# A change to a kernel

A Trainium2 kernel in raw Bass. Each change is traced through the code before it is run; then its result is given, and at the end why.

## The inputs

From the reference program:

~~~python
kernel_name = 'mk_gnn_preln_d2_gnn_r16_b816f7'
~~~

The reference program's inputs, by name, type and shape:

~~~text
x: float32 [6250, 128]
src: int32 [206250]
dst: int32 [206250]
L0_gnn_W_enc: float32 [128, 128]
L0_gnn_b_enc: float32 [128]
L0_gnn_msg_W1: float32 [2, 128, 256]
L0_gnn_msg_b1: float32 [2, 128]
L0_gnn_msg_W2: float32 [2, 128, 128]
L0_gnn_msg_b2: float32 [2, 128]
L0_gnn_upd_W: float32 [2, 128, 256]
L0_gnn_upd_b: float32 [2, 128]
L0_gnn_ln_g: float32 [2, 128]
L0_gnn_ln_b: float32 [2, 128]
L0_gnn_W_out: float32 [128, 128]
L0_gnn_b_out: float32 [128]
L1_gnn_Wl: float32 [3, 128, 128]
L1_gnn_bl: float32 [3, 128]
L1_gnn_Wr: float32 [3, 128, 128]
~~~

## The kernel

This version passes the check below. Parts that the changes do not touch are left out, as marked.

~~~python
from contextlib import ExitStack
import concourse.bass as bass
from concourse import mybir
F32 = mybir.dt.float32
BF16 = mybir.dt.bfloat16
F16 = mybir.dt.float16
I32 = mybir.dt.int32
U8 = mybir.dt.uint8
F32R = mybir.dt.float32r
ALU = mybir.AluOpType
ACT = mybir.ActivationFunctionType
AX = mybir.AxisListType.X
N = 6250
E = 206250
D = 128
P = 125
NT = N // P
ET = E // P
PAIRS = ET // 2
L0 = 2
# ... lines 21 to 24 left out
CP = 2
CROW = CP * D
TOP = 14
LP = 2
STACKED = 96
W = D + 1
CELL = 128
GROUP = 4
PAIRED = NT // 2
# ... lines 34 to 40 left out
BEGIN = [sum(MARKED[:n]) for n in range(BATCH + 1)]
KEPT = 25
KEPT_BUFFERS = 4
CHUNKS = 2 * NT // KEPT
WIDE = 112
SAMPLE = 33
RG = 4
RK = 10
COLS = RG * RK
BOTH = 2 * COLS
SORTS = NT // 2
# ... lines 52 to 54 left out
GW = 32
# ... lines 56 to 58 left out
SPARE_J = 3
BAND = GW // 2
# ... lines 61 to 63 left out
SPAN = [3, 4]
# ... lines 65 to 107 left out
def build(nc, x, src, dst, W_enc, b_enc, msg_W1, msg_b1, msg_W2, msg_b2, upd_W, upd_b, ln_g, ln_b,
          W_out, b_out, Wl, bl, Wr, out):
    with ExitStack() as ctx:
        def sb(name, shape, dt=F32):
            return ctx.enter_context(nc.sbuf_tensor(name, shape, dt))
        def sem(name):
            return ctx.enter_context(nc.semaphore(name))
        table_dram = [nc.dram_tensor(f"table_{n}", [N, CROW], F16, kind="Internal").ap() for n in "ab"]
        sums_dram = [nc.dram_tensor(f"sums_{u}", [N + P, W], F32, kind="Internal").ap() for u in range(2)]
        rows_dram = nc.dram_tensor("rows_of_h", [N, LP * D], F16, kind="Internal").ap()
        nodes_dram = nc.dram_tensor("nodes_of_h", [N, D], F32, kind="Internal").ap()
        far_dram = nc.dram_tensor("rows_far", [N, CROW], F16, kind="Internal").ap()
        cells_dram = nc.dram_tensor("cells_kept", [PAIRED, 128, 2 * NT * 126], F16, kind="Internal").ap()
        slots_dram = [nc.dram_tensor(f"slots_turned_{n}", [NT + 2, KS, RG * CELL], dt, kind="Internal").ap() for n, dt in (("from", F16), ("to", U8))]
        regroup_dram = nc.dram_tensor("slots_regrouped", [128, 2, RG, NT * KS], BF16, kind="Internal").ap()
        stack_dram = nc.dram_tensor("rows_stacked", [RG * GW, NT, CROW], F16, kind="Internal").ap()
# ... lines 124 to 130 left out
        half = NT * ROW // 2
        tabf = sb("tabf", [128, 2 * half])
        TAB = tabf[0:P, :].bitcast(BF16).rearrange("p (n t c d) -> p n t c d", n=2, t=NT, c=PARTS)
        TABQ = tabf[:, 0:NT * 2 * D].bitcast(F16).rearrange("p (n t e) -> p n t e", n=2, t=NT)
        TABH = tabf[0:P, 0:NT * 2 * D].bitcast(F16).rearrange("p (n t c d) -> p n t c d", n=2, t=NT, c=CP)
        TABL = tabf[0:P, 0:NT * LP * D // 2].bitcast(F16).rearrange("p (t c d) -> p t c d", t=NT, c=LP)
# ... lines 137 to 151 left out
        before = sb("before", [P, P])
# ... lines 153 to 168 left out
        reachi = sb("reachi", [128, 2, L1], I32)
# ... lines 170 to 172 left out
        ident_h = sb("ident_h", [128, 128], F16)
# ... lines 174 to 176 left out
        col1 = sb("col1", [128, 128], BF16)
        row1 = sb("row1", [128, 1])
        band = sb("band", [128, BOTH], BF16)
        in_band = sb("in_band", [128, 1])
        tilec = sb("tilec", [128, 2, NT + 2])
        junk = sb("junk", [P, 1])
        zrow = sb("zrow", [P, W])
# ... lines 184 to 190 stand in the diff
        ovone = sb("ovone", [128, 2, 126], F16)
        lo = sb("lo", [1, RG * (NT + 2)])
        loi = sb("loi", [1, RG * (NT + 2)], I32)
        placed = sb("placed", [128, 2])
# ... lines 195 to 200 stand in the diff
        KEPT_AT = 4 * 128
        assert KEPT_AT + KEPT_BUFFERS * kept_words <= arena_words and CHUNKS % KEPT_BUFFERS == 0
        def carver(memory, words):
            at = [0]
            def carve(shape, dt=F32):
                n = 1
                for k in shape[1:]:
                    n *= k
                size = (n + 1) // 2 if dt in (BF16, F16) else n
                a = memory[0:shape[0], at[0]:at[0] + size]
                at[0] += size
                assert at[0] <= words, (at[0], words)
                if dt != F32:
                    a = a.bitcast(dt)[:, 0:n]
                dims = " ".join(f"d{k}" for k in range(1, len(shape)))
                return a.rearrange(f"p ({dims}) -> p {dims}", **{f"d{k}": shape[k] for k in range(1, len(shape))})
            return carve
        carve = carver(tabf[:, 0:(NW + L0) * D], (NW + L0) * D)
# ... lines 219 to 225 left out
        scalei = lifted.bitcast(I32)
        carve = carver(arena, STAGE_WORDS)
        hT = carve([128, 2, 2, 128])
        carve = carver(arena, STAGE_WORDS)
# ... lines 230 to 233 left out
        carve = carver(arena, arena_words)
        srci = carve([P, ET], I32)
        dsti = carve([P, ET], I32)
        sidx = carve([P, 2], I32)
        didx = carve([P, 2], I32)
        widx = carve([P, 2], I32)
        dcol = carve([P, 2])
        drep = carve([P, 2, P])
        same = carve([P, 2, P])
        earlier = carve([P, 2, P])
        nearl = carve([P, 2])
        wsel = carve([P, 2, 2])
        rows = carve([P, 2, 2, CP, D], F16)
        part = carve([P, 2, 2, D])
        msum = carve([P, 2, W])
# ... lines 249 to 263 stand in the diff
            slist[1][n] = [carve([128, 4 * RG * CELL], F16), carve([CP * GW, RG * CELL]).bitcast(U8)]
        carve = carver(arena, arena_words)
        oneE = carve([128, MARKS, max(MARKED) * GROUP, 2, 126], BF16)
        cells = carve([128, RING, GROUP, 126], F16)
        curS2 = carve([128, 2 * NT, 2, 2], BF16)
        kept = [arena[:, KEPT_AT + n * kept_words:KEPT_AT + (n + 1) * kept_words].bitcast(F16) for n in range(KEPT_BUFFERS)]
        carve = carver(Hf, NT * D)
        one_cell = carve([128, 2, COLS, NT], BF16)
        payload = carve([128, BOTH, PAY], BF16)
        one_slot1 = carve([128, COLS, CELL], BF16)
        carve = carver(AGGf, NT * W)
        one_slot0 = carve([128, COLS, CELL], BF16)
# ... lines 276 to 279 left out
        carve = carver(tabf[:, (NW + L0) * D:half], half - (NW + L0) * D)
        from_slots = carve([128, RG, NT, KS], BF16)
        ovint = carve([128, RG, PAIRED], I32)
        squares_lin = carve([128, 2 * L1, D])
        bias2_lin = carve([1, 2, D])
        carve = carver(Hf, NT * D)
        dstl = carve([P, ET], I32)
        samp = carve([P, NT])
        carve = carver(AGGf, NT * W)
        less = carve([P, NT, RG * (NT + 2)], BF16)
        carve = carver(arena, arena_words)
        win = carve([128, 2, BOTH], I32)
# ... lines 292 to 307 left out
        first = carve([128, 2, 3, BOTH])
# ... lines 309 to 323 left out
        counti = carve([128, 128], I32)
        rowi = carve([128, 1], I32)
        tilei = carve([128, 2, NT + 2], I32)
        junki = carve([P, 1], I32)
        STb = carve([TURNED, 2, 2, CELL], F16)
        STu = carve([128, 2, CELL // 2], F32).bitcast(U8).rearrange("p v (u e) -> p v u e", u=2)[:, :, :, 0:CELL]
# ... lines 330 to 421 left out
        o_move = sem("sort_slots_regrouped")
# ... lines 423 to 427 left out
        o_ST = sem("sort_turned_copied")
        o_store = [sem(f"sort_slots_stored{u}") for u in range(2)]
# ... lines 430 to 435 left out
        f_cur = [sem(f"cells_tile_rows_copied{n}") for n in range(2)]
        f_one = sem("cells_count_column_set")
        f_toN = sem("cells_node_onehots_ready")
        f_toE = sem("cells_slot_onehots_ready")
        f_gat = sem("cells_rows_gathered")
        f_msg = sem("cells_messages_ready")
        f_sca = sem("cells_messages_summed")
        f_add = [sem(f"cells_part_added{n}") for n in range(2)]
        f_ovi = sem("cells_overflow_index_copied")
# ... lines 445 to 448 left out
        l_ovi = sem("linear_overflow_index_copied")
        l_ovr = sem("linear_overflow_rows_gathered")
# ... lines 451 to 473 left out
        def hold(eng, name, s, value):
            eng.wait_ge(s, value)
            eng.sem_inc(gate[name], 1)
# ... lines 477 to 482 left out
        def edge_sp(sp, k, miss):
            with sp.If(miss < 1):
                cells_sp(sp, k) if k < L0 else linear_sp(sp, k - L0)
            with sp.If(miss > 0):
                general_sp(sp, k)
                if k == L0 + L1 - 1:
                    sp.wait_ge(s_agg, L0 + L1)
                    for b in range(1, NB_LOOPS):
                        store_result(sp, slice((b - 1) * TB, b * TB))
# ... lines 492 to 521 left out
        def window(eng, at, u, g):
            start = eng.value_load(loi[0:1, at], min_val=0, max_val=E - WIN)
            c = u * COLS + g * RK
            for n, ends in enumerate((src, dst)):
                eng.dma_start(win[:, n, c:c + RK], ends[bass.ds(start, WIN)].rearrange("(p t) -> p t", p=128)).then_inc(o_win, 16)
        def sort_sp(sp, load_weights):
# ... lines 528 to 532 left out
            for g in range(RG):
                window(sp, slice(g * (NT + 2), g * (NT + 2) + 1), 0, g)
            for part in range(2):
                sp.wait_ge(o_read, part + 1)
                windows(lambda g, u: slice(g * (NT + 2) + u + 2 * part + 2, g * (NT + 2) + u + 2 * part + 3))
                load_weights(part)
            with sp.Fori(2, SORTS - 1) as i:
                sp.wait_ge(o_read, i + 1)
                windows(lambda g, u: bass.ds(i * 2 + (g * (NT + 2) + u + 2), 1))
            sp.wait_ge(o_flag, 1)
            for n, held in enumerate((from_slots, to_slots)):
                for j in range(RG):
# ... lines 545 to 551 stand in the diff
                hold(pool, "pool", o_s, m + 1)
                q = [quot[:, v, k, :] for k in range(3)]
                f = [first[:, v, k, :] for k in range(3)]
                a = step.did(pool.tensor_scalar(q[0], s_of[:, v], 0.25, -0.375, ALU.mult, ALU.add))
                step.did(pool.tensor_scalar(f[0], s_of[:, v], float(GW), 1.0, ALU.mult, ALU.add))
                hold(pool, "pool", o_pool, a)
                a = step.did(pool.tensor_scalar(q[1], q[0], MAGIC, None, ALU.add))
# ... lines 559 to 561 left out
                a = step.did(pool.tensor_scalar(f[1], q[2], float(4 * GW), None, ALU.mult))
# ... lines 563 to 567 left out
            with pool.Fori(0, SORTS // 2 - 1) as i:
# ... lines 569 to 571 left out
                step.leave(SORTS // 2 - 1)
            scale_weights()
        def sort_pe(pe, prepare_weights):
# ... lines 575 to 622 left out
            def turn(m, starting=False):
                pe.wait_ge(o_S, m * 2 + 2)
                if not starting:
                    pe.wait_ge(o_ST, m)
                for u in range(2):
                    t = pe.transpose(psTurn[0:128, u * CELL // 2:(u + 1) * CELL // 2].bitcast(BF16), Sb[:, u].rearrange("p a k g -> p (a k g)"),
# ... lines 629 to 649 left out
            with pe.Fori(0, SORTS // 2 - 1) as i:
# ... lines 651 to 657 left out
            m = SORTS - 1
# ... lines 659 to 679 left out
        def sort_act(act, prepare_weights):
# ... lines 681 to 691 left out
            def store(m, v, at, tiles, stored):
                act.wait_ge(o_turn, m + 1)
                if stored is not None:
                    act.wait_ge(o_store[v], stored)
                turned = psTurn[:, 0:CELL].bitcast(BF16).rearrange("p (u e) -> p u e", u=2)
                act.copy(STb[:, v], turned[0:TURNED])
                act.copy(STu[TURN_TO:TURN_TO + TURNED, v], turned[TURN_TO:TURN_TO + TURNED])
                act.copy(XT[:, tiles, :], psTurn[:, 256:512].rearrange("k (w p) -> k w p", w=2)[:, :, 0:P]).then_inc(o_ST, 1)
                act.wait_ge(o_ST, m + 1)
                act.dma_start(slots_dram[0][at].rearrange("o k (g e) -> (k g) o e", g=RG), STb[:, v]).then_inc(o_store[v], 16)
                act.dma_start(slots_dram[1][at].rearrange("o k (g e) -> (k g) o e", g=RG), STu[TURN_TO:TURN_TO + TURNED, v]).then_inc(o_store[v], 16)
# ... lines 703 to 718 left out
            for g in range(RG):
                window(act, slice(g * (NT + 2) + 1, g * (NT + 2) + 2), 1, g)
# ... lines 721 to 724 left out
            for m in range(2):
# ... lines 726 to 728 left out
                if m:
                    store(0, 0, slice(1, 3), slice(0, 2), None)
                    prepare_weights()
                for u in range(2):
                    keep_slots(2 * m + u, u, slice(2 * m + u, 2 * m + u + 1), 1 if m else None)
                act.wait_ge(s_h, 1)
                normalise(lambda w: slice(2 * m + w, 2 * m + w + 1))
            with act.Fori(0, SORTS // 2 - 1) as i:
                for k in range(2):
# ... lines 738 to 740 left out
                    store(i * 2 + (k + 1), 1 - k, bass.ds(i * 4 + (2 * k + 3), 2), bass.ds(i * 4 + (2 * k + 2), 2), i * 32 + 32)
                    for u in range(2):
                        n = i * 4 + (2 * k + u + 4)
                        keep_slots(n, u, bass.ds(n, 1), i * 2 + (k + 2))
                    normalise(lambda w: bass.ds(i * 4 + (2 * k + w + 4), 1))
            m = SORTS - 1
            store(m - 1, 1, slice(2 * m - 1, 2 * m + 1), slice(2 * m - 2, 2 * m), 32 * (SORTS // 2))
            act.wait_ge(s_bound, 1)
            act.activation(bound.rearrange("p l d -> p (l d)"), bank[0][:, 0:L0 * D], ACT.Sqrt, bias=eps[:], scale=512.0).then_inc(s_root, 1)
            for u in range(2):
                keep_slots(2 * m + u, u, slice(2 * m + u, 2 * m + u + 1), m)
            normalise(lambda w: slice(2 * m + w, 2 * m + w + 1))
            store(m, 0, slice(2 * m + 1, 2 * m + 3), slice(2 * m, 2 * m + 2), 32 * (SORTS // 2))
# ... lines 754 to 758 left out
            for u in range(2):
                act.wait_ge(o_store[u], 32 * (SORTS // 2 + 1))
        def sort_dve(dve, input_step):
# ... lines 762 to 766 left out
            for c in range(NB_LOOPS):
                at = slice(c * TB, (c + 1) * TB)
# ... lines 769 to 824 left out
            def place(m, v, starting=False):
                a = step.did(dve.scalar_tensor_tensor(out=keep, in0=rank, scalar=float(GW), in1=others[:, v], op0=ALU.is_lt, op1=ALU.mult))
                dve.wait_ge(o_kj, m + 1)
                b = step.did(dve.tensor_tensor(placing, rank, first[:, v, 2, :], ALU.add))
# ... lines 829 to 849 left out
            def pick_and_find(m, n, v, w, tiles, starting):
# ... lines 851 to 893 left out
                p = step.did(dve.scalar_tensor_tensor(out=keep, in0=rank, scalar=float(GW), in1=others[:, v], op0=ALU.is_lt, op1=ALU.mult))
# ... lines 895 to 898 left out
                q = step.did(dve.tensor_tensor(placing, rank, first[:, v, 2, :], ALU.add))
# ... lines 900 to 928 left out
            def find_slots(m, starting=False):
                dve.wait_ge(o_ovr, m + 1)
                a = step.did(dve.scalar_tensor_tensor(out=oslot, in0=psOver, scalar=float(SPARE_J * GW + 1), in1=over, op0=ALU.add, op1=ALU.mult))
# ... lines 932 to 934 left out
                for u in range(2):
                    if not starting:
                        dve.wait_ge(o_perm, m * 2 + (u - 1))
                    dve.tensor_tensor(pairs(one_slot[u]), columns(col1, CELL, COLS), along(slot1[:, u * COLS:(u + 1) * COLS], CELL), ALU.is_equal
# ... lines 939 to 952 left out
            find_cells(0, 0, slice(0, 2))
# ... lines 954 to 958 left out
            sort_pair(0, 0, 0, True, slice(2, 4))
# ... lines 960 to 963 left out
            sort_pair(1, 2, 1, False, slice(4, 6))
            with dve.Fori(0, SORTS // 2 - 1) as i:
                step.enter(i, 2 * (14 + 6 + 12 + 2))
                for k in range(2):
                    sort_pair(i * 2 + (k + 2), i * 4 + (2 * k + 4), k, False, bass.ds(i * 4 + (2 * k + 6), 2))
                step.leave(SORTS // 2 - 1)
            sort_pair(SORTS - 1, NT - 2, 0, False, None)
            dve.wait_ge(o_S, NT)
            spare = slice(SPARE_J * GW, (SPARE_J + 1) * GW)
            step.did(dve.tensor_scalar(filled, to_slots[:, :, 0:NT].rearrange("p g t k -> p g (t k)"), 0.0, None, ALU.is_gt))
            step.did(dve.tensor_scalar(in_band[:], row1[:], float(SPARE_J * GW + BAND), None, ALU.is_le))
# ... lines 975 to 984 left out
            step.did(dve.tensor_tensor(ovint[spare], both[spare, :, :, 0], both[spare, :, :, 1], ALU.add))
# ... lines 986 to 992 left out
        def group_done(i, k, pos, extra=0):
            return i * BODY + (BODY + k * (PAIRED * BODY + extra) + pos + 1)
# ... lines 995 to 998 left out
        def before_it(i, k, pos, buffers, extra=0):
# ... lines 1000 to 1008 left out
        def visit_base(kk):
            return LEAD + sum(NT * VISIT[q % 2] for q in range(kk))
        def ahead(kk, lead):
            return {0: 0, 1: kk // 2, 2: 2 * kk, 3: 3 * (kk // 2)}[lead]
        def visit_done(i, kk, pos, lead=0):
            return i * VISIT[kk % 2] + (visit_base(kk) + ahead(kk, lead) + pos + 1)
        def before_visit(i, kk, pos, lead=0):
            n = VISIT[kk % 2]
            at = pos % n
            return visit_done(i, kk, pos - (n - 3 if at < 3 else 3 if at < 6 else n), lead)
        def part_of(at):
            return 0 if at < 3 else 1
        def part_end(kk, half):
            return 2 if half == 0 else VISIT[kk % 2] - 1
        def part_done(kk, tile, half):
            return LEAD + kk // 2 * (4 * NT + 1) + kk % 2 * 2 * NT + 2 * tile + half + 1
# ... lines 1025 to 1028 left out
        def tiles_before(kk, with_spare):
            return kk * NT + (kk // 2 if with_spare else 0)
        def part_sums(u, p, width):
            return psA[u][0:P, p * D:p * D + width].rearrange("p (o d) -> p o d", o=1)
        def cells_sp(sp, l):
            def lists(kk, w, half, at, free):
                sp.wait_ge(f_toN, free)
                ks = HALVES[kk % 2]
                k0, k1 = ks[3 * half], ks[part_end(kk, half)] + 1
                for a, rows in ((0, 128), (1, CP * GW)):
                    sp.dma_start(slist[w][half][a][0:rows, 0:(k1 - k0) * RG * CELL], slots_dram[a][at, k0:k1, :]
                                 .rearrange("o k e -> o (k e)").to_broadcast([rows, (k1 - k0) * RG * CELL])).then_inc(f_list[w][half], 16)
            def stack(w, at, free):
                sp.wait_ge(f_cur[1], free)
                for c in range(CP):
                    sp.dma_start(stack_in[w][c * GW:(c + 1) * GW], stack_dram[:, at, c * D:(c + 1) * D].rearrange("(g i) o d -> (o i) g d", g=RG)).then_inc(f_stk[w], 16)
            for u in range(2):
                sp.wait_ge(o_store[u], 32 * (SORTS // 2 + 1))
            for w in range(2):
                if w and l == 0:
                    sp.wait_ge(s_h, 1 + NB_LOOPS)
                for half in range(2):
                    lists(2 * l, w, half, slice(1 + w, 2 + w), LEAD + l * (4 * NT + 1))
            for c in range(NB_LOOPS):
                sp.wait_ge(m_low, l * DUOS + (c + 1) * PER)
                sp.dma_start(stack_dram[:, c * TB:(c + 1) * TB].rearrange("q t e -> q (t e)"),
                             TABQ[:, 1, c * TB:(c + 1) * TB].rearrange("q t e -> q (t e)")).then_inc(f_stack[c // 2], 16)
                for a, b in ((0, WIDE), (WIDE, P)):
                    sp.dma_start(far_dram.rearrange("(p t) d -> p t d", p=P)[a:b, c * TB:(c + 1) * TB, :].rearrange("p t d -> p (t d)"),
                                 TABH[a:b, 0, c * TB:(c + 1) * TB].rearrange("p t c d -> p (t c d)")).then_inc(f_table, 16)
# ... lines 1059 to 1065 stand in the diff
                def ask(i, w):
# ... lines 1067 to 1073 stand in the diff
                if h:
                    with sp.Fori(0, NT // 2 - 1) as i:
                        pair(i)
                else:
# ... lines 1078 to 1084 stand in the diff
                    with sp.Fori(TB * (NB_LOOPS - 1) // 2 - 1, NT // 2 - 1) as i:
                        pair(i)
# ... lines 1087 to 1101 stand in the diff
            def power_of_two(to, at, raised, lifted):
                a = step.did(pool.tensor_scalar(raised, at, 2.0 ** 23, None, ALU.mult))
                hold(pool, "pool", s_factor, a)
                a = step.did(pool.tensor_tensor(lifted, at, raised, ALU.add))
                hold(pool, "pool", s_factor, a)
                a = step.did(pool.tensor_tensor(to, lifted, raised, ALU.subtract))
                hold(pool, "pool", s_factor, a)
# ... lines 1109 to 1124 left out
            a = step.did(pool.tensor_scalar(reach[:, 4, :], reach[:, 3, :].bitcast(I32), -0.5, float((2 * (127 + TOP) + 127) << 22),
# ... lines 1126 to 1130 left out
            a = step.did(pool.tensor_scalar(reach[:, 6, :], reach[:, 5, :].bitcast(I32), -1.0, float(254 << 23), ALU.mult, ALU.add))
# ... lines 1132 to 1136 left out
            hold(pool, "pool", s_mean, 2)
            for l in range(L1):
                pool.tensor_scalar(invdegs[l][:, 1:NT + 1], invdeg[:], reachi[0:P, 1, l:l + 1].bitcast(F32), None, ALU.mult).then_inc(s_mean, 1)
        def cells_pool(pool, l):
            hold(pool, "pool", m_low, (l + 1) * DUOS)
            hold(pool, "pool", m_self, (l + 1) * DUOS)
            pool.memset(msgs[:, :, :, D:W], 1.0).then_inc(f_one, 1)
# ... lines 1144 to 1161 stand in the diff
                n, ks = VISIT[h], HALVES[h]
# ... lines 1163 to 1172 stand in the diff
                    part = part_of(at)
                    for g in range(RG):
                        here = (at - 3 * part) * RG * CELL + g * CELL
                        for p in range(CP):
                            for j in range(RG):
                                q = j * GW
                                s = 4 * k + j
                                if s < NT:
                                    fr, rows = toN[part][:, here + q:here + q + GW], TABH[:, 0, s, p, :]
                                elif j == SPARE_J:
                                    fr, rows = ident_h[:, g * GW:(g + 1) * GW], ovrows[:, p, :]
                                else:
                                    continue
                                pe.matmul(psCell[b][q:q + GW, g * D:(g + 1) * D], fr, rows, start=g == 0 and p == 0, stop=False,
                                          tile_position=(0, q), skip_group_check=True)
                        for j in range(RG):
                            q = j * GW
                            m = pe.matmul(psCell[b][q:q + GW, g * D:(g + 1) * D], toB[part][:, here + q:here + q + GW], cur[:, part, g, :],
                                          start=g == 0 and 4 * k + j >= NT and j != SPARE_J, stop=True,
                                          tile_position=(0, q), skip_group_check=True)
                    m.then_inc(f_gat, 1)
                def scatter(i, pos):
                    pe.wait_ge(f_msg, visit_done(i, kk, pos))
                    half = part_of(pos)
# ... lines 1197 to 1209 stand in the diff
                with pe.Fori(0, NT) as i:
                    for pos in range(n):
                        gather(i, pos + 2)
                        scatter(i, pos)
        def cells_act(act, l):
            def own_rows(half, u, loaded, free):
                if loaded is not None:
                    act.wait_ge(f_stk[u], loaded)
                act.wait_ge(f_gat, free)
# ... lines 1219 to 1225 stand in the diff
                act.wait_ge(f_sca, visit_base(kk))
# ... lines 1227 to 1240 stand in the diff
                n = VISIT[h]
                def by_node(i, w, tile, half):
                    v = (w + tile) % 2
                    spare = kk // 2 if (v, half) == (0, 0) else 0
                    dve.wait_ge(f_list[v][half], i * 32 + 32 * (kk * (NT // 2) + spare + (w + tile) // 2 + 1))
# ... lines 1246 to 1251 stand in the diff
                    grid = [128, count, RG, GW]
# ... lines 1253 to 1258 stand in the diff
                def sums(half, at, done, before):
                    hold(dve, "dve", f_sca, done)
                    hold(dve, "dve", f_add[1 - half], before)
                    dve.tensor_tensor(AGGs[:, at, :], AGGs[:, at, :], part_sums(half, 0, W), ALU.add).then_inc(f_add[half], 1)
                if h == 0:
                    dve.wait_ge(m_self, (l + 1) * DUOS)
                    dve.wait_ge(m_low, (l + 1) * DUOS)
# ... lines 1266 to 1274 stand in the diff
                        sums(1, bass.ds(i * 2 + w, 1), i * (2 * n) + visit_done(w - 1, kk, n - 1), i * 2 + (kk * NT + w + 1))
                        by_slot(i, w, 0, 1)
                        by_node(i, w, 1, 0)
                        sums(0, bass.ds(i * 2 + (w + 1), 1), i * (2 * n) + visit_done(w, kk, 2), i * 2 + (kk * (NT + 1) + w + 2))
                        by_slot(i, w, 1, 0)
                sums(1, slice(NT, NT + 1), visit_done(NT - 1, kk, n - 1), (kk + 1) * NT + 1)
            dve.wait_ge(f_add[1], 1 + 2 * (l + 1) * (NT + 1))
            dve.wait_ge(f_add[0], 1 + 2 * (l + 1) * NT)
            dve.sem_inc(s_agg, 1)
        def kept_chunk(i, l, c):
            return i * CHUNKS + ((l - 1) * PAIRED * CHUNKS + c)
        def linear_sp(sp, l):
            if l == 0:
                with sp.Fori(0, PAIRED) as i:
                    for pos in range(BODY):
                        sp.wait_ge(l_Cc, group_done(i, 0, pos))
                        sp.dma_start(cells_dram[bass.ds(i, 1), :, pos * GROUP * 126:(pos + 1) * GROUP * 126].rearrange("o p e -> (o p) e"),
                                     cells[:, pos % RING].rearrange("p c e -> p (c e)")).then_inc(l_keep[pos % RING], 16)
                for kept_slot in l_keep:
                    sp.wait_ge(kept_slot, 16 + 16 * (PAIRED * BODY // RING))
# ... lines 1295 to 1297 left out
            def loads(i):
                for c in range(CHUNKS):
                    sp.wait_ge(l_chunk, kept_chunk(i, l, c) + 1)
                    sp.dma_start(kept[c % KEPT_BUFFERS], cells_dram[bass.ds(i, 1), :, c * KEPT * 126:(c + 1) * KEPT * 126]
                                 .rearrange("o p e -> (o p) e")).then_inc(l_load[c % KEPT_BUFFERS], 16)
            if l < L1 - 1:
                with sp.Fori(0, PAIRED) as i:
                    loads(i)
                return
            for b in range(NB_LOOPS):
                with sp.Fori(b * PER, (b + 1) * PER) as i:
                    loads(i)
                if b:
                    sp.wait_ge(p_done, (NT + 1) * l + 1 + TB * b)
                    store_result(sp, slice((b - 1) * TB, b * TB))
        def linear_pool(pool, l):
            def own_slots(tile, u):
                at = u * NT
                for a in range(2):
                    pool.tensor_copy(curS2[:, at:at + 4 * FULL, a, :].rearrange("p (k j) e -> p k j e", j=RG),
# ... lines 1318 to 1327 stand in the diff
                pool.memset(cells[:], 0.0).then_inc(l_clear, 1)
                hold(pool, "pool", l_clear, 1)
                hold(pool, "pool", l_list, 16)
                pool.memset(regroup[:, :, :, NT, :], 0.0).then_inc(l_clear, 1)
                hold(pool, "pool", l_clear, 2)
# ... lines 1333 to 1338 stand in the diff
                if l == 0:
                    hold(pool, "pool", l_from, marked(i, -1))
# ... lines 1341 to 1346 stand in the diff
                n = batch_of(pos % BODY)
                if pos % BODY == BEGIN[n]:
                    pe.wait_ge(l_from, marked(i, n + BATCH * (pos // BODY)))
                pe.wait_ge(l_Cc, before_it(i, l, pos, RING))
                for c in range(GROUP):
                    at = (pos % BODY - BEGIN[n]) * GROUP + c
# ... lines 1353 to 1355 left out
            def far_total(i, u):
                pe.wait_ge(l_ovr, i * 16 + 16 * (l * PAIRED + 1))
                pe.wait_ge(l_ovo[u], i + (l * PAIRED + 1))
                pe.matmul(psA[u][0:P, 0:LP * D], ovone[:, u, 0:P], ovrow[:], start=False, stop=False, skip_group_check=True).then_inc(l_ovd[u], 1)
            def total(i, pos):
                pe.wait_ge(l_Cc, group_done(i, 0, pos))
                for u in range(2):
                    if pos == LAST[u]:
                        far_total(i, u)
# ... lines 1365 to 1369 left out
                    m = pe.matmul(psA[u][0:P, 0:LP * D], cells[0:P, pos % RING, c, 0:P], TABL[:, t].rearrange("p c d -> p (c d)"),
                                  start=t == 0, stop=t == NT - 1, skip_group_check=True)
                m.then_inc(l_sum, 1)
            def total_kept(i, c):
                rounds = CHUNKS // KEPT_BUFFERS
                pe.wait_ge(l_load[c % KEPT_BUFFERS], i * (16 * rounds) + (16 * ((l - 1) * PAIRED * rounds + c // KEPT_BUFFERS + 1)))
# ... lines 1376 to 1384 stand in the diff
                m.then_inc(l_chunk, 1)
            if l:
                pe.wait_ge(s_tab, (l + 1) * NB_LOOPS)
                with pe.Fori(0, PAIRED) as i:
                    for c in range(CHUNKS):
                        total_kept(i, c)
# ... lines 1391 to 1393 left out
            with pe.Fori(0, PAIRED) as i:
# ... lines 1395 to 1397 left out
        def linear_act(act, l):
# ... lines 1399 to 1401 left out
            with act.Fori(0, PAIRED) as i:
# ... lines 1403 to 1408 left out
        def counts_dve(dve, l):
# ... lines 1410 to 1418 left out
            def far_onehots(i, u):
                hold(dve, "dve", l_ovd[u], i + (l * PAIRED + 1))
                dve.tensor_scalar(ovone[:, u, :], colg[:], ovto[:, bass.ds(i * 2 + u, 1)], None, ALU.is_equal).then_inc(l_ovo[u], 1)
# ... lines 1422 to 1440 left out
            if l:
                with dve.Fori(0, PAIRED) as i:
                    far_onehots(i, 0)
                    sums_kept(i, bass.ds(i * 2, 1), 1, -1)
                    far_onehots(i, 1)
                    sums_kept(i, bass.ds(i * 2 + 1, 1), 0, CHUNKS // 2 - 1)
                sums_kept(PAIRED, slice(NT, NT + 1), 1, -1)
# ... lines 1448 to 1452 left out
            with dve.Fori(0, PAIRED) as i:
                for n in range(BATCH):
# ... lines 1455 to 1458 left out
                    if n == 2:
                        sums(i, bass.ds(i * 2, 1), 1, -1)
                    if n == batch_of(LAST[0]) + 2:
                        sums(i, bass.ds(i * 2 + 1, 1), 0, LAST[0])
            onehots(PAIRED, 0)
            sums(PAIRED, slice(NT, NT + 1), 1, -1)
# ... lines 1465 to 1491 left out
        def general_pool(pool, k):
# ... lines 1493 to 1501 left out
            with pool.Fori(0, PAIRS) as i:
                hold(pool, "pool", g_msg, i * 2 + done)
                hold(pool, "pool", g_widx, i * 2 + done)
                for u in range(2):
                    pool.tensor_copy(sidx[:, u:u + 1], srci[:, bass.ds(i * 2 + u, 1)])
                    pool.tensor_copy(didx[:, u:u + 1], dsti[:, bass.ds(i * 2 + u, 1)]).then_inc(g_idx, 1)
                hold(pool, "pool", g_idx, i * 2 + done)
                for u in range(2):
                    if k >= L0:
                        pool.indirect_dma_start(part[:, u, 0, :], None, nodes_dram, bass.IndirectOffsetOnAxis(ap=sidx[:, u:u + 1], axis=0)
                                                ).then_inc(rows_got(k)[u], 16)
                        continue
                    for n in range(tables):
                        pool.indirect_dma_start(rows[:, u, n].rearrange("p c d -> p (c d)"), None, table_dram[n],
                                                bass.IndirectOffsetOnAxis(ap=(sidx, didx)[n][:, u:u + 1], axis=0)
                                                ).then_inc(rows_got(k)[u], 16)
                for u in range(2):
                    hold(pool, "pool", g_cp, i * 2 + (u + 1 + done))
                    hold(pool, "pool", g_add[k // 2][u], i * 16 + added(k))
                    pool.indirect_dma_start(sums_dram[u], bass.IndirectOffsetOnAxis(ap=widx[:, u:u + 1], axis=0),
# ... lines 1522 to 1557 left out
        def duo(q):
            return slice(2 * q, 2 * q + 2)
        def block_of(c):
            return slice(c * TB, (c + 1) * TB)
# ... lines 1562 to 1594 left out
        def first_pe(pe):
            pe.wait_ge(o_ST, SORTS)
# ... lines 1597 to 1636 left out
        def first_act(act):
            act.wait_ge(o_move, 48 * RG)
# ... lines 1639 to 1709 left out
                reused(dve, m_low, done - 2)
                dve.tensor_tensor(raws[:, q % 3].rearrange("p t n d -> p t (n d)"), psAB[q % 2][0:P, :].rearrange("p (t e) -> p t e", t=2),
                                  abias[:, l:l + 1].rearrange("p o n d -> p o (n d)").to_broadcast([P, 2, 2 * D]), ALU.add).then_inc(m_raw, 1)
                dve.wait_ge(m_raw, done + 1)
                reused(dve, m_self, done - 2)
                dve.tensor_tensor(selfm[:, q % 3], raws[:, q % 3, :, 0, :], raws[:, q % 3, :, 1, :], ALU.add).then_inc(m_sum, 1)
# ... lines 1716 to 1721 stand in the diff
            dve.tensor_reduce(widest[:], summed[:, 0:L1], AX, ALU.max).then_inc(s_norms, 1)
            for p in range(MULT, DUOS + MULT):
                split_dve(dve, 0, p)
        def between_dve(dve, step, l):
            last = l + 1 == L0
            if l == 0:
                dve.wait_ge(s_agg, 1)
# ... lines 1729 to 1772 left out
        def first_pool(pool):
            hold(pool, "pool", o_ST, SORTS)
# ... lines 1775 to 1805 left out
        def store_rows(act, c):
            at = slice(c * TB, (c + 1) * TB)
# ... lines 1808 to 1937 left out
        def _(sp):
# ... lines 1939 to 1968 left out
            sp.wait_ge(o_move, 48 * RG)
# ... lines 1970 to 1974 left out
            store_result(sp, slice(NT - TB, NT))
            sp.wait_ge(s_out, 32 * NB_LOOPS)
        @block.gpsimd
        def _(pool):
# ... lines 1979 to 1992 left out
            for g in range(RG):
                for all_of, value in ((group0, float(g * GW)), (group1, float(min(GW, P - g * GW)))):
# ... lines 1995 to 1999 left out
            for g in range(RG):
                pool.tensor_scalar(starts_at[:, g, :], tilei[:, 0, :], float(g * GW), None, ALU.add).then_inc(s_pset, 1)
# ... lines 2002 to 2016 left out
                pool.sem_inc(empty, BODY)
            for empty in (f_toN, f_toE, f_gat, f_msg, f_sca):
                pool.sem_inc(empty, LEAD)
            for empty in f_add + l_ovd + f_cur[1:]:
                pool.sem_inc(empty, 1)
            pool.sem_inc(o_store[1], 32)
            for stored in l_keep:
                pool.sem_inc(stored, 16)
            pool.sem_inc(l_chunk, KEPT_BUFFERS)
            pool.memset(to_slots[:, :, NT, :], 0.0).then_inc(f_pad, 1)
            hold(pool, "pool", f_pad, 1)
            pool.memset(selfs[:, 0:1], 0.0).then_inc(f_pad, 1)
            hold(pool, "pool", f_pad, 2)
            pool.memset(tabf[P // 32 * 32:128, NT * D:NT * 2 * D], 0.0).then_inc(f_pad, 1)
            hold(pool, "pool", f_pad, 3)
            def prepare_weights():
                hold(pool, "pool", s_w, 16 * LOADS)
                for l, c in enumerate([C_B2 + l for l in range(L0)] + [C_ENC]):
# ... lines 2035 to 2043 left out
            def scale_weights():
# ... lines 2045 to 2063 left out
                pool.tensor_scalar(inverse, power.bitcast(I32), -1.0, float((254 + TOP) << 23), ALU.mult, ALU.add).then_inc(s_power, 1)
# ... lines 2065 to 2134 left out
        def _(dve):
# ... lines 2136 to 2138 left out
            for b in range(CP):
                step.did(dve.tensor_scalar(row32[b * GW:(b + 1) * GW], row1[b * GW:(b + 1) * GW], float(b * GW), None, ALU.subtract))
            for g in range(RG):
                rows = slice(g * GW, (g + 1) * GW)
                step.did(dve.tensor_scalar(colg[rows, :], col1[rows, 0:126], float(g * GW), None, ALU.subtract))
            step.last()
            for g in range(1, RG):
                step.did(dve.memset(colg[g * GW:(g + 1) * GW, g * GW - 1:g * GW], -1.0))
# ... lines 2147 to 2176 left out
~~~

## The check

Each version is built for the chip and then run in the instruction-level simulator with its race detector on. The run must end, and the outputs must be finite and agree with the reference within bounds. A version can fail by a data race, a semaphore race, a deadlock, NaN or inf, wrong values, a read of memory that it has not written, or a refusal by the build. The simulator fills memory that was never written with NaN and refuses most reads of bytes that still belong to an earlier tile.

## Change 1, to the kernel above

~~~diff
--- before.py
+++ after.py
@@ -184,7 +184,7 @@
         to_slots = sb("to_slots", [128, RG, NT + 1, KS], BF16)
         row32 = sb("row32", [CP * GW, 1])
         colg = sb("colg", [128, 126], BF16)
-        ovidx = sb("ovidx", [128, PAIRED], I32)
+        ovidx = sb("ovidx", [128, PAIRED + 1], I32)
         ovto = sb("ovto", [128, NT])
         ovcur = sb("ovcur", [128, 2], I32)
         ovrow = sb("ovrow", [128, LP * D], F16)
@@ -195,6 +195,7 @@
         missing = sb("missing", [1, 2])
         missingi = sb("missingi", [1, 1], I32)
         arena_words = 11808
+        STAGE_USED = 2 * 2 * 128 + 3 * 2 * D + 3 * 2 * 2 * D + 3 * 2 * D
         STAGE_WORDS = PB * 2 * D * 4 + 4 * 128
         arena = sb("arena", [128, arena_words])
         kept_words = KEPT * 126 // 2
@@ -249,15 +250,16 @@
         msg = carve([P, 2, W])
         carve = carver(arena, arena_words)
         toN = [carve([P, n * RG * CELL], F16) for n in SPAN]
+        toE = [carve([128, n, RG, GW]) for n in SPAN]
+        carve([128, STAGE_USED - sum(n * RG * CELL // 2 + n * RG * GW for n in SPAN)])
         toB = [carve([STACKED, n * RG * CELL], F16) for n in SPAN]
-        toE = [carve([128, n, RG, GW]) for n in SPAN]
-        cur = carve([STACKED, 2, RG, D], F16)
         ovrows = carve([128, CP, D], F16)
         carve = carver(arena[:, STAGE_WORDS:], arena_words - STAGE_WORDS)
         slist = [[None, None], [None, None]]
         for n in range(2):
             slist[0][n] = [carve([128, 4 * RG * CELL], F16), carve([CP * GW, RG * CELL]).bitcast(U8)]
         msgs = carve([128, CELL_RING, RG, W + 1])
+        cur = carve([STACKED, 2, RG, D], F16)
         carve = carver(tabf[:, NT * 2 * D:2 * half], 2 * half - NT * 2 * D)
         stack_in = [carve([CP * GW, RG, D], F16) for _ in range(2)]
         for n in range(2):
@@ -545,7 +547,7 @@
                     sp.dma_start(regroup_dram[:, n, j].rearrange("(g r) e -> r g e", g=RG),
                                  held[j * GW:(j + 1) * GW, :, 0:NT].rearrange("r g t k -> r g (t k)")).then_inc(o_move, 16)
             for g in range(RG):
-                sp.dma_start(ovidx[g * GW:(g + 1) * GW], ovint[SPARE_J * GW:(SPARE_J + 1) * GW, g, :]).then_inc(o_move, 16)
+                sp.dma_start(ovidx[g * GW:(g + 1) * GW, 0:PAIRED], ovint[SPARE_J * GW:(SPARE_J + 1) * GW, g, :]).then_inc(o_move, 16)
         def sort_pool(pool, prepare_weights, scale_weights):
             step = Steps(pool, o_pool)
             def starts(m, v):
@@ -1059,7 +1061,7 @@
                 if c == 2:
                     sp.wait_ge(f_stack[0], 32 * (l + 1))
                     for w in range(2):
-                        stack(w, slice(w, w + 1), 1 + tiles_before(2 * l, False))
+                        stack(w, slice(w, w + 1), 1 + tiles_before(2 * l, True))
             sp.wait_ge(f_stack[1], 32 * (l + 1))
             for h in range(2):
                 kk = 2 * l + h
@@ -1067,7 +1069,7 @@
                     for half in range(2):
                         lists(kk, 1 - w, half, bass.ds(i * 2 + (w + 2), 1), i * 4 + part_done(kk, w - 1, half))
                         if half == 0:
-                            stack(1 - w, bass.ds(i * 2 + (w + 1), 1), i * 2 + (1 + tiles_before(kk, False) + w))
+                            stack(1 - w, bass.ds(i * 2 + (w + 1), 1), i * 2 + (2 + tiles_before(kk, True) + w))
                 def pair(i):
                     for w in range(2):
                         ask(i, w)
@@ -1078,7 +1080,7 @@
                     for half in range(2):
                         lists(kk, 0, half, slice(3, 4), part_done(kk, 0, half))
                         if half == 0:
-                            stack(0, slice(2, 3), 2 + tiles_before(kk, False))
+                            stack(0, slice(2, 3), 2 + tiles_before(kk, True))
                     with sp.Fori(1, TB * (NB_LOOPS - 1) // 2 - 1) as i:
                         pair(i)
                     sp.wait_ge(f_stack[2], 16 * (l + 1))
@@ -1087,15 +1089,15 @@
                 for half in range(2):
                     lists(kk, 1, half, slice(NT, NT + 1), part_done(kk, NT - 3, half))
                     if half == 0:
-                        stack(1, slice(NT - 1, NT), 1 + tiles_before(kk, False) + NT - 2)
+                        stack(1, slice(NT - 1, NT), 1 + tiles_before(kk, True) + NT - 1)
                 if h == 0:
                     for half in range(2):
                         lists(kk + 1, 0, half, slice(1, 2), part_done(kk, NT - 2, half))
                         if half == 0:
-                            stack(0, slice(0, 1), 1 + tiles_before(kk, False) + NT - 1)
+                            stack(0, slice(0, 1), 1 + tiles_before(kk, True) + NT)
                 else:
                     lists(kk, 0, 0, slice(NT, NT + 1), part_done(kk, NT - 2, 0))
-                    stack(0, slice(NT - 1, NT), 1 + tiles_before(kk, False) + NT - 1)
+                    stack(0, slice(NT - 1, NT), 1 + tiles_before(kk, True) + NT)
         def linear_factors(pool):
             step = Steps(pool, s_factor)
             squared = reach[:, 0, :]
@@ -1144,18 +1146,22 @@
             linear_factors(pool) if l == 0 else scaled_means(pool)
             if l == 0:
                 hold(pool, "pool", o_move, 48 * RG)
+            def next_index(t):
+                at = slice(t, t + 1) if isinstance(t, int) else bass.ds(t, 1)
+                pool.tensor_copy(ovcur[:, 0:1], ovidx[:, at]).then_inc(f_ovi, 1)
             def far_rows(t):
-                pool.tensor_copy(ovcur[:, 0:1], ovidx[:, bass.ds(t, 1)]).then_inc(f_ovi, 1)
-                hold(pool, "pool", f_ovi, t + (l * PAIRED + 1))
+                hold(pool, "pool", f_ovi, t + (l * (PAIRED + 1) + 1))
                 pool.indirect_dma_start(ovrows.rearrange("p c d -> p (c d)"), None, far_dram,
                                         bass.IndirectOffsetOnAxis(ap=ovcur[:, 0:1], axis=0)).then_inc(f_over, 16)
             kk = 2 * l + 1
+            next_index(0)
             hold(pool, "pool", f_table, 32 * NB_LOOPS * (l + 1))
             with pool.Fori(0, PAIRED) as i:
                 hold(pool, "pool", f_gat, i * (2 * VISIT[1]) + visit_done(-1, kk, VISIT[1] - 1, 2))
                 far_rows(i)
                 pool.wait_ge(f_over, i * 16 + (l * PAIRED + 1) * 16)
                 pool.sem_inc(f_far, 2)
+                next_index(i + 1)
         def cells_pe(pe, l):
             for h in range(2):
                 kk = 2 * l + h
@@ -1163,10 +1169,7 @@
                 def gather(i, pos):
                     at, tile = pos % n, pos // n
                     if at in (0, 3):
-                        half = part_of(at)
-                        pe.wait_ge(f_cur[half], i + (tiles_before(kk, half == 0) + tile + 1 + half))
-                        pe.wait_ge(f_toN, i * 2 + part_done(kk, tile, half))
-                    pe.wait_ge(f_msg, before_visit(i, kk, pos))
+                        pe.wait_ge(f_toN, i * 2 + part_done(kk, tile, part_of(at)))
                     if ks[at] == SPARE:
                         pe.wait_ge(f_far, i + (l * NT + tile + 1))
                     b, k = SLOT[at], ks[at]
@@ -1197,13 +1200,12 @@
                     first = pos in (0, 3)
                     if first:
                         pe.wait_ge(f_toE, i * 2 + marks_done(kk, 0, half))
-                        pe.wait_ge(f_add[half], i + (kk * (NT + half) + 1 + half))
                     for g in range(RG):
                         q = g * GW
                         m = pe.matmul(psA[half][q:q + GW, 0:W], toE[half][:, pos - 3 * half, g, :], msgs[:, SLOT[pos], g, 0:W], start=first,
                                       stop=pos == part_end(kk, half), tile_position=(0, q), skip_group_check=True)
                     m.then_inc(f_sca, 1)
-                pe.wait_ge(f_one, 4 * (l + 1))
+                pe.wait_ge(f_one, 4 + l)
                 pe.wait_ge(f_msg, visit_base(kk))
                 for pos in range(2):
                     gather(0, pos)
@@ -1219,7 +1221,8 @@
                 act.copy(cur[0:CP * GW, half], stack_in[u]).then_inc(f_cur[half], 1)
             act.wait_ge(m_self, (l + 1) * DUOS)
             act.wait_ge(m_low, (l + 1) * DUOS)
-            own_rows(0, 0, 32 * (l * (NT + 1) + 1), visit_base(2 * l) + ahead(2 * l, 2))
+            for half in range(2):
+                own_rows(half, 0, 32 * (l * (NT + 1) + 1), visit_base(2 * l) + ahead(2 * l, 2))
             for h in range(2):
                 kk = 2 * l + h
                 n = VISIT[h]
@@ -1227,14 +1230,14 @@
                 with act.Fori(0, NT // 2) as i:
                     for w in range(2):
                         for pos in range(n):
+                            if pos == 2:
+                                own_rows(0, 1 - w, i * 32 + 32 * (kk * (NT // 2) + (kk // 2 if w else 0) + 1 + w), i * (2 * n) + visit_done(w, kk, 2, 2))
+                            if pos == n - 1:
+                                own_rows(1, 1 - w, None, i * (2 * n) + visit_done(w, kk, n - 1, 2))
                             act.wait_ge(f_gat, i * (2 * n) + visit_done(w, kk, pos, 2))
                             act.wait_ge(f_sca, i * (2 * n) + before_visit(w, kk, pos))
                             act.activation(msgs[:, SLOT[pos], :, 0:D], psCell[SLOT[pos]].rearrange("p (c d) -> p c d", d=D), ACT.Relu
                                            ).then_inc(f_msg, 1)
-                            if pos == 0:
-                                own_rows(1, w, None, i * (2 * n) + visit_done(w - 1, kk, n - 1, 2))
-                            if pos == 3:
-                                own_rows(0, 1 - w, i * 32 + 32 * (kk * (NT // 2) + (kk // 2 if w else 0) + 1 + w), i * (2 * n) + visit_done(w, kk, 2, 2))
         def cells_dve(dve, l):
             for h in range(2):
                 kk = 2 * l + h
@@ -1246,6 +1249,7 @@
                     dve.wait_ge(f_gat, i * (2 * n) + visit_done(w + tile - 1, kk, part_end(kk, half), 2))
                     span = slice(0, positions(kk, half) * RG * CELL)
                     dve.tensor_scalar(toN[half][:, span], slist[v][half][0][0:P, span], row1[0:P, :], None, ALU.is_equal)
+                    hold(dve, "dve", f_cur[half], i * 2 + (tiles_before(kk, True) + w + tile + 1 + half))
                     dve.tensor_scalar(toB[half][0:CP * GW, span], slist[v][half][1][:, span], row32[:], None, ALU.is_equal).then_inc(f_toN, 1)
                 def by_slot(i, w, tile, half):
                     count = positions(kk, half)
@@ -1253,6 +1257,7 @@
                     at = slice(w + tile, w + tile + 1) if isinstance(i, int) else bass.ds(i * 2 + (w + tile), 1)
                     k0 = HALVES[h][3 * half]
                     dve.wait_ge(f_sca, i * (2 * n) + visit_done(w + tile - 1, kk, part_end(kk, half)))
+                    dve.wait_ge(f_add[half], i * 2 + (kk * (NT + half) + w + tile + 1 + half))
                     dve.tensor_tensor(toE[half][:, 0:count], col1[:, 0:GW].rearrange("p (o u e) -> p o u e", o=1, u=1).to_broadcast(grid),
                                       to_slots[:, :, at, k0:k0 + count].rearrange("p g o k -> p (o k) g").rearrange("p k (g e) -> p k g e", e=1)
                                       .to_broadcast(grid), ALU.is_equal).then_inc(f_toE, 1)
@@ -1266,9 +1271,6 @@
                     by_node(0, 0, 0, 0)
                 dve.wait_ge(f_toE, LEAD + kk * (2 * NT + 1))
                 by_slot(0, 0, 0, 0)
-                if h == 0:
-                    for unused in (toB[0], cur, toB[1]):
-                        dve.memset(unused[CP * GW:STACKED], 0.0).then_inc(f_one, 1)
                 with dve.Fori(0, NT // 2) as i:
                     for w in range(2):
                         by_node(i, w, 0, 1)
@@ -1318,10 +1320,12 @@
                                      regroup[:, a, :, tile, 0:FULL].rearrange("p j o k -> p k j o").to_broadcast([128, FULL, RG, 2]))
                     o = pool.tensor_copy(curS2[:, at + 4 * FULL:at + NT, a, :], regroup[:, a, 0:2, tile, FULL].to_broadcast([128, 2, 2]))
                 o.then_inc(l_own, 1)
+            def next_index(i):
+                at = slice(i, i + 1) if isinstance(i, int) else bass.ds(i, 1)
+                pool.tensor_copy(ovcur[:, 0:1], ovidx[:, at]).then_inc(l_ovi, 1)
             def far_rows(i):
+                hold(pool, "pool", l_ovi, i + (l * (PAIRED + 1) + 1))
                 hold(pool, "pool", l_ovd[1], i + (l * PAIRED + 1))
-                pool.tensor_copy(ovcur[:, 0:1], ovidx[:, bass.ds(i, 1)]).then_inc(l_ovi, 1)
-                hold(pool, "pool", l_ovi, i + (l * PAIRED + 1))
                 pool.indirect_dma_start(ovrow[:], None, rows_dram, bass.IndirectOffsetOnAxis(ap=ovcur[:, 0:1], axis=0)
                                         ).then_inc(l_ovr, 16)
             if l == 0:
@@ -1333,6 +1337,7 @@
                 pool.tensor_copy(ovto[:], regroup[:, 1, SPARE_J, 0:NT, SPARE]).then_inc(l_clear, 1)
                 hold(pool, "pool", s_tab, (l + 1) * NB_LOOPS)
                 own_slots(slice(0, 1), 0)
+            next_index(0)
             hold(pool, "pool", h_rows, 32 * NB_LOOPS * (l + 1))
             with pool.Fori(0, PAIRED) as i:
                 far_rows(i)
@@ -1341,6 +1346,8 @@
                     own_slots(bass.ds(i * 2 + 1, 1), 1)
                     hold(pool, "pool", l_from, marked(i, batch_of(LAST[0])))
                     own_slots(bass.ds(i * 2 + 2, 1), 0)
+                hold(pool, "pool", l_ovr, i * 16 + 16 * (l * PAIRED + 1))
+                next_index(i + 1)
         def linear_pe(pe, l):
             def count(i, pos):
                 b = pos % BODY % RING
@@ -1376,9 +1383,11 @@
                 u, first = divmod(c * KEPT, NT)
                 if first == 0:
                     pe.wait_ge(l_agg, i * 2 + (l * (NT + 1) + u + 2))
-                if first + KEPT == NT:
+                if u == 0 and first + KEPT == NT:
                     far_total(i, u)
                 for k in range(KEPT):
+                    if u == 1 and first + k == 1:
+                        far_total(i, u)
                     m = pe.matmul(psA[u][0:P, 0:LP * D], kept[c % KEPT_BUFFERS][0:P, k * 126:k * 126 + P],
                                   TABL[:, first + k].rearrange("p c d -> p (c d)"),
                                   start=first + k == 0, stop=first + k == NT - 1, skip_group_check=True)
@@ -1716,6 +1725,11 @@
         def first_dve(dve):
             dve.wait_ge(s_pset, CONSTANTS + L0 + 2)
             dve.tensor_copy(AGG[:, :, D], selfs[0:P, 1:NT + 1])
+            dve.wait_ge(o_ST, SORTS)
+            for u in range(2):
+                dve.wait_ge(o_store[u], 32 * (SORTS // 2 + 1))
+            for unused in (toB[0], toB[1], cur):
+                dve.memset(unused[CP * GW:STACKED], 0.0).then_inc(f_one, 1)
             dve.wait_ge(s_norms, 3)
             summed = psum[:, 2:4, :].rearrange("p b (w d) -> p (b w) d", d=D)
             dve.tensor_reduce(norms[:], summed, AX, ALU.add).then_inc(s_norms, 1)
~~~

### Trace

1. Hunks, in order.
- `ovidx` grows to PAIRED+1 = 26 columns; its loads write `0:PAIRED`.
- `STAGE_USED` is added. In the arena `toE` and a pad come before `toB`; `cur` moves behind `msgs`.
- Every `stack` wait on `f_cur[1]` changes.
- Pool gets `next_index`, a prefetch of `ovcur`, with `f_ovi`/`l_ovi` at 26 per layer.
- `gather` loses its waits on `f_cur` and `f_msg`; `scatter` loses `f_add`; `f_one` becomes 4+l.
- ScalarE's `own_rows` calls move. DVE gains waits on `f_cur` in `by_node` and on `f_add` in `by_slot`.
- The memsets of rows 64:96 of `toB` and `cur` move to `first_dve`.
- `far_total` for u=1 moves to k=1.

2. Arena words. STAGE_USED = 512+768+1536+768 = 3584. `toN` takes 768+1024 and `toE` 384+512, together 2688; the pad is 896. `toB` is 3584..5376 and `ovrows` ends at 5504. The old carving ended at 5120. STAGE_WORDS is PB·1024+512; PB is not printed. PB=4 (4608) would already have put the old tail under `slist`, and PB=5 gives 5632, above 5504. Behind it, `slist` takes 2·(1024+512)=3072, `msgs` 520 per ring slot and `cur` 512. `before_visit` uses distances n-3, 3 and n, which fits four slots: 2080. With PB=5 the end is 5632+3072+2080+512 = 11296 of 11808. The carver asserts the limit.

3. Do rows 64:96 stay zero through l=1? They are now written once. `toN` and `toE` lie under staging and are rewritten per tile; `toB` starts at 3584. The printed `hT` is 512 words; `raws` (3·2·2·D) and `selfm` (3·2·D) match terms of STAGE_USED. Lines 230 to 233 are left out, so the remaining term is not checked. `cur` lies beyond STAGE_WORDS. The per-tile writes touch only `0:CP * GW`.

4. Can the early memsets hit live sort data? DVE first waits `o_ST` >= 25 and both `o_store` >= 32·13 = 416. Slot 0 has 13 stores of 32 = 416; slot 1 has 12 plus the preset 32 = 416. Those waits cover the turned transposes and the store DMAs. Other sort scratch under `toB` is read by DVE itself, whose wait for `o_flag` >= 3 in `load_flag` covers those reads, or by PE before its last `turn`, which `o_ST` covers. PE needs `f_one` >= 4 at l=0: three memsets plus the pool's memset of `msgs`; at l=1 it needs 5. The fifth increment waits for layer 1's `m_low`, so it cannot stand in for one of the first four.

5. PE without `f_msg` in `gather`. For visit v, `gather` writes psCell slot b, whose last ScalarE read is three or more visits back. PE's order is `gather(i, pos + 2)`, `scatter(i, pos)`. Before gather v, scatter v-3 ran `pe.wait_ge(f_msg, visit_done(i, kk, pos))`. For n=6 the distances are 3, for n=7 they are 4, 3 and 7, so v-3 covers them all. At a phase start `pe.wait_ge(f_msg, visit_base(kk))` does it. Closed.

6. PE without `f_cur`. `toB` is written after `hold(dve, "dve", f_cur[half], ...)` and increments `f_toN`, which PE awaits. Counts for half 0: one initial plus 50 per phase, 101 per layer; kk=0 tile 0 needs 1, kk=1 tile 0 needs 51, its spare tile 50 needs 48+50+1+1+1 = 101, kk=2 tile 0 needs 102. Half 1 has a preset 1 plus the same increments: kk=0 tile 0 needs 2, kk=1 tile 0 needs 52. All are reached.

7. Is `cur` overwritten too soon? At pos 2 `own_rows(0, 1 - w)` waits for `f_gat` of visit 2 of this tile, the end of half 0. At pos n-1 the half 1 copy waits for visit n-1. Both gathers are then finished. The half 1 copy follows the half 0 `f_stk` wait on the same engine, so its source has landed.

8. Are the stack buffers reused safely, and can SP stall? After tile t, `f_cur[1]` is tiles_before+2+t. `ask(i,w)` loads tile 2i+w+1 over tile 2i+w-1 and waits 2i+2+w, which means tile 2i+w is copied: one tile more than reuse needs. That copy comes at visit n-1 of tile 2i+w-1, which needs only lists and stack already requested. The special load of tile 2 waits 2, the copy of tile 0. Tile 49 waits NT more than tiles_before, the spare 1+NT more: 101 at kk=1, reached after tile 49. No cycle.

9. DVE order. `by_node(t, half 1)` needs ScalarE at visit n-1 of t-1. That needs gather n-1, behind scatter n-4, whose `toE` comes from `by_slot` calls for t-1, earlier on DVE. `by_node(t, half 0)` needs visit 2 of t-1, likewise fed by earlier marks. No circular wait.

10. `scatter` without `f_add`. `by_slot` now waits `f_add[half]`: half 1 tile w needs kk·51+w+2, and preset 1 plus w+1 additions give w+2; kk=1 tile 0 needs 53 = 1+51+1. Half 0 tile w+1 needs w+2, also met. PE's `f_toE` wait then orders the psA overwrite after the addition that read it.

11. Linear layers. At c=2, k=0 opens psA[1] with start; `far_total(i, 1)` runs at k=1 with start=False, so it adds rather than clears. DVE issues `far_onehots(i, 1)` before the sum of u=0, so the earlier need is fed. Pool's next `ovrow` gather still waits `l_ovd[1]`, after both readers.

12. `ovcur`. The copy for i+1 waits `f_over`/`l_ovr`, so the DMA has finished with the old indices. Counts: copy 0 gives l·26+1, trip t needs t+l·26+1. The last copy of one layer and the first of the next write the same column with no printed wait between them. Both are Pool copies over identical partitions; the Trainium skill says core k finishes its share of N before starting N+1, so on the chip each core writes its own partitions in order; whether the race detector accepts that without a wait is open.

13. Column 25 of `ovidx`. At i=24 `next_index(25)` is inside the 26 columns, but the printed loads fill `0:PAIRED`. No printed line writes column 25; setup lines are left out. Does its content reach anything? It lands in `ovcur`, which the next `next_index(0)` overwrites before any indirect DMA. It is int32 to int32, so a NaN fill would be carried as a number and never used as an index. Under a strict reading, it is a read of unwritten memory.

14. Weighing. The waits count out and every removed PE wait has a substitute. The riskiest new access is the last `next_index(25)`, a dead int32 read; the closing line is `next_index(0)` before the next `far_rows`. If anything fails first, that unwritten read is likeliest, then staging in the unprinted lines. The forecast is a pass with that reservation.

Verdict before the run: it passes the check (chance of passing: 66 in 100).

### Result

The version read memory that it had not written, or went out of bounds.

~~~text
RuntimeError: Attempt to read data for sbuf tensor ovidx (id: 55) accessed memory that's uninitialized
~~~

## Trying a fix

Step 13 found this fault: `ovidx` (id: 55) in the message is the source of `next_index(25)`, its spare column. A repair must write that column once, before Pool's loops, which then keep their prefetch. The same unused copies also get the wait that step 12 found missing.

~~~diff
--- before.py
+++ after.py
@@ -1163,4 +1163,5 @@
                 pool.sem_inc(f_far, 2)
                 next_index(i + 1)
+            hold(pool, "pool", f_ovi, (l + 1) * (PAIRED + 1))
         def cells_pe(pe, l):
             for h in range(2):
@@ -1349,4 +1350,5 @@
                 hold(pool, "pool", l_ovr, i * 16 + 16 * (l * PAIRED + 1))
                 next_index(i + 1)
+            hold(pool, "pool", l_ovi, (l + 1) * (PAIRED + 1))
         def linear_pe(pe, l):
             def count(i, pos):
@@ -2044,4 +2046,6 @@
             pool.memset(tabf[P // 32 * 32:128, NT * D:NT * 2 * D], 0.0).then_inc(f_pad, 1)
             hold(pool, "pool", f_pad, 3)
+            pool.memset(ovidx[:, PAIRED:PAIRED + 1].bitcast(F32), 0.0).then_inc(f_pad, 1)
+            hold(pool, "pool", f_pad, 4)
             def prepare_weights():
                 hold(pool, "pool", s_w, 16 * LOADS)
~~~

The memset fills column 25 on all 128 partitions, and the wait for 4 completes it before any `next_index`. The loads touch only `0:PAIRED`. Each layer makes 26 copies, so the two closing waits are met. A left-out user of `f_pad` could count differently, though a wait for 3 would stay valid. The staging behind `toB` and other late accesses were hidden by this early stop, and remain the larger doubt. Chance of passing: 72 in 100.

The patched version passed the check.

The run confirms that column 25 lacked a write; the patched version was not run on a chip. The memset removes the unwritten read, but it only quiets the check: the results do not change, since no index uses the value. "A repair must write that column once" is too strong: leaving the copy out of the last trip, with the counts lowered to `PAIRED` copies per layer, should also do (not run). The two closing waits may be more order than needed, as no run tested them alone. The prefetch stays.

## Why change 1 failed

The check's own text decides the case: a read of memory that was never written can fail a version, whatever becomes of the value. Before the change, `far_rows` copied the column of its own trip, 0 to 24, and `hold(pool, "pool", o_move, 48 * RG)` had waited for the DMAs that fill those columns. On a chip the copy would move leftover bits that no index uses, so only the checker objects (not run).

The trace in hindsight. Step 13 found the place, then asked whether the content would "reach anything", answered with a dead value and kept the strict reading only as a last remark, although the check lists "a read of memory that it has not written" as a failure by itself. Step 14 repeated this: it called `next_index(0)` "the closing line". That line closes the use of the value, not the read. The remark that a NaN fill "would be carried as a number" assumed that the simulator judges the value; the message shows it refusing the read. The read is certain at i = 24 of the first layer, and no printed line writes its column, so the strict reading should have set the forecast to a failure.

Step 12 went too far with "no printed wait between them": in `cells_pool` the waits for `m_low` and `m_self` stand before `next_index(0)`. It is true that no printed wait there counts the increment of the last copy. The patched version adds such a wait after each loop, on `f_ovi` and on `l_ovi`, for `(l + 1) * (PAIRED + 1)`. Whether the race detector would have objected without them is not run.

To carry over. When a prefetch runs one trip past its list and the buffer is widened to fit, find the write of the extra column; under this check a dead value still counts as an unwritten read.
